# A change to a kernel

A Trainium2 kernel in raw Bass. Each change is traced through the code before it is run; then its result is given, and at the end why.

## The inputs

From the reference program:

~~~python
kernel_name = 'mk_recurrent_d4_jaxref_r8_c0a422'
~~~

The reference program's inputs, by name, type and shape:

~~~text
L0_attn_hidden_states: float32 [2, 1024, 128]
L0_attn_w_q: float32 [32, 128]
L0_attn_w_k: float32 [32, 128]
L0_attn_w_v: float32 [32, 128]
L0_attn_w_o: float32 [128, 32]
L0_attn_gate: float32 [1]
L0_attn_memory: float32 [32, 32]
L0_attn_memory_norm: float32 [32]
L0_ffn_cond: float32 [4, 512, 64]
L0_ffn_mask: float32 [4, 512]
L0_ffn_W_shared: float32 [128, 128]
L0_ffn_W_expert: float32 [128, 128]
L0_ffn_W_gate: float32 [128, 7]
L0_ffn_bias: float32 [128]
L1_attn_W_in: float32 [128, 512]
L1_attn_b_in: float32 [512]
L1_attn_W_xp: float32 [256, 64]
L1_attn_b_xp: float32 [64]
L1_attn_W_dt: float32 [256, 128]
L1_attn_b_dt: float32 [128]
L1_attn_W_out: float32 [256, 128]
L1_attn_b_out: float32 [128]
L1_attn_A_log: float32 [64]
L1_attn_D: float32 [128]
L1_ffn_norm_weight: float32 [128]
L1_ffn_router_w: float32 [8, 128]
L1_ffn_sw1: float32 [128, 512]
L1_ffn_sb1: float32 [512]
L1_ffn_sw2: float32 [512, 128]
L1_ffn_sb2: float32 [128]
L1_ffn_ew1: float32 [8, 128, 512]
L1_ffn_eb1: float32 [8, 512]
L1_ffn_ew2: float32 [8, 512, 128]
L1_ffn_eb2: float32 [8, 128]
L2_attn_w_G: float32 [8, 4, 128]
L2_attn_b_G: float32 [8, 4]
L2_attn_w_K: float32 [8, 64, 128]
L2_attn_w_V: float32 [8, 64, 128]
L2_attn_w_Q: float32 [8, 64, 128]
L2_attn_w_O: float32 [512, 128]
L2_attn_init_K_rec: float32 [4, 32, 64]
L2_attn_init_V_rec: float32 [4, 32, 64]
L2_ffn_W_r: float32 [128, 128]
L2_ffn_W_k: float32 [128, 128]
L2_ffn_W_v: float32 [128, 128]
L2_ffn_mu_r: float32 [128]
L2_ffn_mu_k: float32 [128]
L3_attn_w_qkv: float32 [192, 128]
L3_attn_w_out: float32 [128, 64]
L3_attn_b_out: float32 [128]
L3_ffn_router_w: float32 [16, 128]
L3_ffn_router_bias: float32 [16]
L3_ffn_up_proj: float32 [16, 128, 64]
L3_ffn_gate_proj: float32 [16, 128, 64]
L3_ffn_down_proj: float32 [16, 64, 128]
L3_ffn_sh_gate: float32 [128, 128]
L3_ffn_sh_up: float32 [128, 128]
L3_ffn_sh_down: float32 [128, 128]
~~~

## The kernel

This version passes the check below. Parts that the changes do not touch are left out, as marked.

~~~python
# ... lines 1 to 5 stand in the diff
ALU = mybir.AluOpType
ACT = mybir.ActivationFunctionType
AX = mybir.AxisListType
F32 = mybir.dt.float32
BF16 = mybir.dt.bfloat16
U32 = mybir.dt.uint32
B, T, D = 2, 1024, 128
P = 128
GT = 512
G = T // GT
# ... lines 16 to 19 left out
EPS = 1e-5
# ... lines 21 to 25 left out
HJ = H1 // P
NH, NE, L, DK = 8, 4, 32, 64
NB = T // L
GB = GT // L
E3, H3 = 16, 64
EP3 = E3 // 2
# ... lines 32 to 37 stand in the diff
         ("gate", 1)]
SMALL0 = [("mem", DM + 1), ("wo", D)]
PACK1 = [("win", 512), ("wdt", 2 * D), ("wxp", 2 * ST), ("wout", 2 * D), ("rw", E1), ("sw1", H1), ("sw2", HJ * D)]
BIAS1 = [("bin", 4), ("bdt", 1), ("bout", 1), ("dskip", 1), ("wn", 1), ("sb1", HJ), ("sb2", 1), ("eb1", E1 * HJ)]
# ... lines 42 to 46 left out
CONST = [("ident", P), ("center", P), ("mean", P), ("causal", P), ("ones", P), ("iota", E3)]
CONSTB = [("ident", P), ("above", P), ("sel_q", P), ("cage", NE * 2 * L), ("sel_p", EP3 * P), ("sel_e", NE),
          ("sel_he", NH * NE)]
def constants():
    k = np.arange(P)
    eye = np.eye(P, dtype=np.float32)
    c = dict(ident=eye, center=eye - np.float32(1 / D), mean=np.full((P, P), 1 / D, np.float32),
# ... lines 54 to 65 left out
    return (np.concatenate([c[n].astype(np.float32) for n, _ in CONST], 1),
            np.concatenate([b[n].astype(mybir.dt.np(BF16)) for n, _ in CONSTB], 1))
def columns(pack):
    at, out = 0, {}
# ... lines 70 to 73 left out
class Steps:
    def __init__(self, sem, reached):
        self.sem, self.count, self.reached = sem, 0, reached
    def step(self, *milestone, by=1):
        self.count += by
        if milestone:
            self.reached[milestone] = (self.sem.name, self.count)
        return self.sem, by
def four_layers(nc, known, x_in, cf, cb, p0, s0, p1, b1, s1, eb2, ew1, ew2, p2, bg, p3, wout3, out):
    reached = {}
    with ExitStack() as ctx:
        def sb(name, shape, dt=F32):
            return ctx.enter_context(nc.sbuf_tensor(name, shape, dt))
        sems = {}
        def sem(name):
            sems[name] = ctx.enter_context(nc.semaphore(name))
            return sems[name]
        def at(*milestone):
            name, value = known.get(milestone, ("next_x", 16))
            return sems[name], value
        def packed(tile, pack):
            where, _ = columns(pack)
# ... lines 96 to 109 left out
        W1 = packed(w1t, PACK1) | packed(w1b, BIAS1)
# ... lines 111 to 113 left out
        K, KB = packed(const, CONST), packed(constb, CONSTB)
        ident = K["ident"]
        center = K["center"]
        mean = K["mean"]
# ... lines 118 to 133 left out
        x0 = sb("x0", [P, T])
# ... lines 135 to 137 left out
        xn = [xn_a[:, 1:T + 1], xn_b[:, :], xn_a[:, 1:T + 1], xn_b[:, :]]
        sq = sb("sq", [P, 2, GT])
        rs = sb("rs", [P, 2, GT])
# ... lines 141 to 167 left out
        s1out = take([GT])
# ... lines 169 to 248 left out
        s3h = take([GT])
# ... lines 250 to 255 left out
        assert max(ends) <= ROOM, ends
        bank = [ctx.enter_context(nc.psum_tensor(f"bank{i}", [P, GT], F32)) for i in range(8)]
# ... lines 258 to 263 stand in the diff
        def gs(g):
            return slice(g * GT, (g + 1) * GT)
        def cs(c):
            return slice(c * CT, (c + 1) * CT)
        with nc.Block() as block:
            @block.sync
            def _(sp):
                xv = x_in.rearrange("b p t -> (b p) t")
                for name, pieces in (
                        ("first", ((const[:], cf), (x0[:], xv[0:P]), (w0t[:], p0), (w0s[:], s0), (w1b[:], b1),
                                   (w1s[:], s1), (w_bg[:], bg))),
                        ("one", ((w1t[:], p1), (w_eb2[:], eb2))),
                        ("experts", ((w_ew1[:], ew1), (w_ew2[:], ew2))),
                        ("three", ((w3t[:], p3), (w_out3[:], wout3)))):
# ... lines 278 to 283 stand in the diff
                pool.dma_start(w2t[:], p2).then_inc(ready["two"], 16)
                for tile, v in ((xn_a, 0.0), (vtok0, 1.0), (logit, -3e38), (state, 0.0)):
                    nc.gpsimd.memset(tile[:], v).then_inc(*once.step())
                pool.wait_ge(once.sem, once.count)
            @block.vector
            def _(dve):
                dve.wait_ge(ready["first"], 16 * 7)
                v = once_v
                def done():
                    dve.wait_ge(v.sem, v.count)
                nc.vector.tensor_scalar(half0[:], W0["bias"], 0.5, None, ALU.mult).then_inc(*v.step())
                nc.vector.tensor_scalar(half1[:, 0:4], W1["bin"], 0.5, None, ALU.mult).then_inc(*v.step())
                nc.vector.tensor_scalar(half1[:, 4:5], W1["sb2"], 0.5, None, ALU.mult).then_inc(*v.step())
                nc.vector.tensor_scalar(neg_bg[:], w_bg[:], -1.0, None, ALU.mult).then_inc(*v.step())
                nc.vector.tensor_reduce(flag[:, 2:3], W0["mnorm"], AX.X, ALU.add).then_inc(*v.step())
                done()
                nc.vector.tensor_scalar(flag[:, 2:3], flag[:, 2:3], EPS_MEM, None, ALU.is_ge).then_inc(*v.step())
                dve.wait_ge(once_a.sem, 1)
                nc.vector.tensor_scalar(flag[:, 3:4], flag[:, 3:4], 1.0, None, ALU.add).then_inc(*v.step())
                done()
                nc.vector.reciprocal(flag[:, 3:4], flag[:, 3:4]).then_inc(*v.step())
                done()
                nc.vector.tensor_tensor(flag[:, 1:2], flag[:, 3:4], flag[:, 2:3], ALU.mult).then_inc(*v.step())
# ... lines 307 to 322 stand in the diff
                    ov = out.rearrange("b p t -> (b p) t")
                    sp.wait_ge(*at("x", 1, G - 1))
                    sp.dma_start(x0[:], xv[bass.ds((B - 1 - b) * P, P)]).then_inc(next_x, 16)
                    for g in range(G):
                        sp.wait_ge(*at("x out", g))
                        sp.dma_start(ov[bass.ds(b * P, P), gs(g)], x[:, gs(g)]).then_inc(stores, 16)
                    sp.wait_ge(stores, 16 * G)
                    sp.wait_ge(next_x, 16)
                @block.tensor
                def _(pe):
                    now = [0]
                    growing = set()
                    def step(*m):
                        growing.discard(m)
                        return prog["tensor", now[0]].step(*m)
                    def fresh(ring, *job):
                        while True:
                            i = rings[ring][turn[ring] % 4]
                            turn[ring] += 1
                            if owner.get(i) not in growing:
                                break
                        if job[0] in ("ff", "s", "o3"):
                            growing.add(job)
                        if i in owner:
                            pe.wait_ge(*at(*owner[i], "read"))
                        owner[i] = job
                        reached[job + ("bank",)] = i
                        return bank[i]
# ... lines 351 to 358 stand in the diff
                        pe.wait_ge(*at("sq", l, g))
                        mm(fresh("quick", "var", l, g)[:], mean[:], sq[:, g]).then_inc(*step("var", l, g))
                    def head(l, g):
                        norm(l, g)
# ... lines 363 to 369 stand in the diff
                        for c in range(C):
                            i = mm(o[:, c * KVG:(c + 1) * KVG], xg[:, cs(c)], W0["wkvg"])
                        i.then_inc(*step("kvg0", g))
                        ff = fresh("slow", "ff", 0, g)
                        mm(ff[:], W0["wsh"], xg, stop=False)
# ... lines 375 to 379 left out
                        o = fresh("slow", "kv0", g)
# ... lines 381 to 394 left out
                        for c in range(C):
                            i = mm(ff[:, cs(c)], ysc[:, g, c], ident[:], start=False, stop=c == C - 1)
                        i.then_inc(*step("ff", 0, g))
# ... lines 398 to 415 left out
                        o = fresh("slow", "s", 0, g)
                        pe.wait_ge(*at("comb0", g))
                        mm(o[:], S0["wo"], comb0[:, g]).then_inc(*step("s", 0, g))
                    def layer1(g):
                        xg = xn[1][:, gs(g)]
                        o = fresh("quick", "rt1", g)
                        pe.wait_ge(*at("nm", g))
                        for c in range(C):
                            t = slice(g * GT + c * CT, g * GT + (c + 1) * CT)
                            i = mm(o[:, c * E1:(c + 1) * E1], nm[:, t], W1["rw"])
                        i.then_inc(*step("rt1", g))
                        pe.wait_ge(*at("xn", 1, g))
                        for j in range(4):
                            mm(fresh("quick", "xr", g, j)[:], W1["win"][:, cs(j)], xg).then_inc(*step("xr", g, j))
                        ff = fresh("slow", "ff", 1, g)
                        if g == 0:
                            pe.wait_ge(ready["experts"], 32)
                        def first(e):
                            for j in range(HJ):
                                w = W1["sw1"][:, cs(j)] if e == E1 else w_ew1[:, e, cs(j)]
                                mm(fresh("quick", "h1", g, e, j)[:], w, nm[:, gs(g)]).then_inc(*step("h1", g, e, j))
                        def second(e):
                            h = hid[:, e % 2]
                            if e == E1:
                                pe.wait_ge(*at("hid", g, e, 2))
                                pe.wait_ge(*at("hid", g, e, 3))
                                for j in range(HJ):
                                    i = mm(ff[:], W1["sw2"][:, cs(j)], h[:, j], start=False, stop=False)
                                i.then_inc(*step("eo", g, e))
                                return
                            o = fresh("slow", "eo", g, e)
# ... lines 447 to 453 left out
                        first(0)
                        o = fresh("quick", "dt", g)
                        pe.wait_ge(*at("xi", g, 1))
                        for j in range(2):
                            i = mm(o[:], W1["wdt"][:, cs(j)], xi[:, j, gs(g)], start=j == 0, stop=j == 1)
                        i.then_inc(*step("dt", g))
                        o = fresh("quick", "bx", g)
                        for j in range(2):
                            i = mm(o[0:ST], W1["wxp"][:, j * ST:(j + 1) * ST], xi[:, j, gs(g)], start=j == 0,
                                   stop=j == 1)
                        i.then_inc(*step("bx", g))
                        first(1)
                        coming = (1, 1) if g == 0 else (2, 0)
                        norm(*coming)
                        o = fresh("quick", "md", g)
                        pe.wait_ge(*at("delta", g))
                        mm(o[0:ST], mean[:, 0:ST], dab[:]).then_inc(*step("md", g))
                        second(0)
                        first(2)
                        variance(*coming)
# ... lines 474 to 476 left out
                        mm(o[:], ones[:], states[:, gs(g)]).then_inc(*step("ss", g))
# ... lines 478 to 482 left out
                        first(3)
                        pe.wait_ge(*at("cbt_s", g))
                        mm(ff[:], w_eb2[:], cbt1[:, g], stop=False)
# ... lines 486 to 488 left out
                        for j in range(2):
                            i = mm(o[:], W1["wout"][:, cs(j)], xi[:, j, gs(g)], start=j == 0, stop=j == 1)
                        i.then_inc(*step("wo1", g))
                        for e in range(4, E1 + 1):
                            first(e)
# ... lines 494 to 498 left out
                        for c in range(C):
                            i = mm(ff[:, cs(c)], acc[:, c], ident[:], start=False, stop=c == C - 1)
                        i.then_inc(*step("ff", 1, g))
                    def gates(g):
                        if g == 0:
                            pe.wait_ge(ready["two"], 32)
                        pe.wait_ge(*at("xn", 2, g))
                        mm(fresh("quick", "gt", g)[0:32], W2["wg"], xn[2][:, gs(g)]).then_inc(*step("gt", g))
                    def layer2_rec(g):
                        xg = xn[2][:, gs(g)]
# ... lines 509 to 609 left out
                    def entry3(g):
                        xg = xn[3][:, gs(g)]
                        if g == 0:
                            pe.wait_ge(ready["three"], 32)
                        pe.wait_ge(*at("xn", 3, g))
# ... lines 615 to 625 left out
                    def layer3(g):
# ... lines 627 to 660 left out
                        def first(k):
# ... lines 662 to 665 left out
                        def weights(k):
                            o = fresh("slow", "cb3", g, k)
                            pe.wait_ge(*at("ct3_s", g))
                            mm(o[:], sel_p[:, k], ct3[:, g]).then_inc(*step("cbb3", g, k))
                        def second(k):
                            pe.wait_ge(*at("hh3", g, k))
                            w = W3["shd"] if k == EP3 else W3["down"][:, cs(k)]
                            i = mm(ff[:], w, hh3[:, k % 3], start=k == EP3, stop=k == EP3 - 1)
                            i.then_inc(*(step("ff", 3, g) if k == EP3 - 1 else step("dn3", g, k)))
                        units = [EP3] + list(range(EP3))
                        entry = entry3(1)
                        for i in range(len(units) + 2):
                            if i < len(units):
                                first(units[i])
                            if i == 2:
                                ob = fresh("slow", "o3", g)
                                ff = fresh("slow", "ff", 3, g)
                                o = fresh("slow", "ct3", g)
# ... lines 684 to 686 left out
                                    j = nc.tensor.transpose(ct_out[:, cs(c)], cb3[:, g * C + c], identb[:])
                                j.then_inc(*step("ct3", g))
                            if g == 0 and i == 1:
# ... lines 690 to 695 stand in the diff
                                turned(i // 2)
                            if 2 <= i <= len(units):
                                weights(units[i - 1])
# ... lines 699 to 702 left out
                            if 6 <= i and g == 0:
                                next(entry, None)
                            if i == len(units):
# ... lines 706 to 708 left out
                                    j = nc.tensor.transpose(o[0:DK, cs(c)], ot3[:, g % 2, c], ident[:])
                                j.then_inc(*step("ob3", g))
# ... lines 711 to 723 stand in the diff
                        layer1(g)
                    now[0] = 2
                    for g in range(G):
# ... lines 727 to 729 left out
                    for g in range(G):
                        layer3(g)
                def psum(*job):
                    return bank[known.get(job + ("bank",), 0)]
                @block.scalar
                def _(act):
                    now = [0]
                    def step(*m):
                        return prog["scalar", now[0]].step(*m)
                    def after(*needs):
                        s = prog["scalar", now[0]]
                        if not s.count and now[0]:
                            s = prog["scalar", now[0] - 1]
                        if s.count:
                            act.wait_ge(s.sem, s.count)
                        for m in needs:
                            act.wait_ge(*at(*m))
                    def fn(o, i, f, bias=0.0, scale=1.0, **kw):
                        return nc.scalar.activation(o, i, f, bias=bias, scale=scale, **kw)
                    def square(l, g):
                        after(("xc", l, g), *([("xn", l - 1, g)] if l else []))
                        fn(sq[:, g], psum("xc", l, g)[:], ACT.Square).then_inc(*step("sq", l, g))
                    def logs(l, g):
                        after()
                        fn(called[:], mean[:, 0:1], ACT.Ln).then_inc(*step())
                        after(("var", l, g))
                        fn(rs[:, g], psum("var", l, g)[:], ACT.Ln, bias=EPS).then_inc(*step("var", l, g, "read"))
                        if l == 1:
                            fn(rs2[:], psum("var", l, g)[:], ACT.Ln, bias=EPS * EPS_RMS, scale=1 + EPS_RMS).then_inc(
                                *step())
                            reached[("var", l, g, "read")] = (s_now().sem.name, s_now().count)
                    def powers(l, g):
                        after()
                        fn(rs[:, g], rs[:, g], ACT.Exp, scale=-0.5).then_inc(*step("rs", l, g))
                        if l == 1:
                            fn(rs2[:], rs2[:], ACT.Exp, scale=-0.5).then_inc(*step("rs2", g))
                    def rsqrt(l, g):
                        logs(l, g)
                        powers(l, g)
                    def s_now():
                        return prog["scalar", now[0]]
                    def norm(l, g):
                        square(l, g)
                        rsqrt(l, g)
                    def gate(l, g, src, bias, *needs):
                        after(*needs, *([("x", l + 1, 0) if l < 3 else ("x out", 0)] if g else []))
                        fn(tz[:], src, ACT.Tanh, scale=0.5, bias=bias).then_inc(*step("tz", l, g))
                    def layer0(g):
                        after(("qk0", g))
                        qk = psum("qk0", g)[0:2 * DM]
                        fn(ek[:, g], qk, ACT.Relu, scale=-1.0).then_inc(*step())
                        after()
                        fn(ek[:, g], ek[:, g], ACT.Exp, scale=-1.0).then_inc(*step("ek", g))
                        yield
                        after(("kvg0", g))
                        kv = psum("kvg0", g)[:, 0:C * KVG].rearrange("p (c k) -> p c k", k=KVG)
                        fn(vtok0[:, g * C:(g + 1) * C, 0:DM], kv[:, :, DM:2 * DM], ACT.Copy).then_inc(
                            *step("vtok0", g))
                        fn(et[:, g], kv[:, :, 0:DM], ACT.Relu, scale=-1.0).then_inc(*step())
                        after()
                        fn(et[:, g], et[:, g], ACT.Exp, scale=-1.0).then_inc(*step("et", g))
                        yield
                        after(("gdiff", g))
                        fn(gw[:, g * C:(g + 1) * C, 1], gw[:, g * C:(g + 1) * C, 0], ACT.Exp).then_inc(
                            *step("gexp", g))
                        yield
                        after(("ff", 0, g))
                        fn(tz0[:, g], psum("ff", 0, g)[:], ACT.Tanh, scale=0.5, bias=half0[:]).then_inc(*step("tz", 0, g))
                        yield
                        after(("ct0", g))
                        fn(comb0[:, g], psum("ct0", g)[0:DM], ACT.Copy).then_inc(*step("comb0", g))
                        reached[("ct0", g, "read")] = reached[("comb0", g)]
                    def layer1(g):
                        def relus(e):
                            for j in range(1, HJ, 2):
# ... lines 805 to 810 left out
                                bias = W1["sb1"][:, j:j + 1] if e == E1 else W1["eb1"][:, e * HJ + j:e * HJ + j + 1]
                                fn(hid[:, e % 2, j], psum("h1", g, e, j)[:], ACT.Relu, bias=bias).then_inc(
# ... lines 813 to 815 left out
                        fn(pr[:, g * C:(g + 1) * C], psum("rt1", g)[:, 0:C * E1].rearrange(
                            "p (c k) -> p c k", k=E1), ACT.Exp, scale=-1.0).then_inc(*step("rt1", g, "read"))
                        for j in range(4):
                            after(("xr", g, j), *([("tx1", g, j - 2)] if j >= 2 else [("tx1", 0, j + 2)] if g else []))
                            fn(tx[:, j % 2], psum("xr", g, j)[:], ACT.Tanh, scale=0.5,
                               bias=half1[:, j:j + 1]).then_inc(*step("tx", g, j))
                        relus(0)
                        after(("dt", g))
                        fn(dab[:], psum("dt", g)[:], ACT.Abs, bias=W1["bdt"]).then_inc(*step("dabs", g))
                        after()
                        fn(dab[:], dab[:], ACT.Exp, scale=-1.0).then_inc(*step())
                        after()
                        fn(dab[:], dab[:], ACT.Ln, bias=1.0).then_inc(*step("dab", g))
                        after(("bx", g))
                        fn(bx[:, gs(g)], psum("bx", g)[0:ST], ACT.Identity, bias=S1["bxp"]).then_inc(
                            *step("bx", g, "read"))
                        fn(xd[:], xn[1][:, gs(g)], ACT.Identity, bias=W1["bout"], scale=W1["dskip"]).then_inc(
# ... lines 833 to 837 left out
                        fn(decay[:, gs(g)], psum("md", g)[0:ST], ACT.Exp, scale=neg_a[:]).then_inc(
# ... lines 839 to 853 left out
                    def gates(g):
                        after(("gt", g), *([("g3", 0)] if g else []))
                        fn(gfm[:, 0], psum("gt", g)[0:32], ACT.Exp, scale=-1.0, bias=neg_bg[:]).then_inc(
                            *step("gt", g, "read"))
                    def layer2_rec(g):
                        if g == 0:
                            after(("x", 2, 1))
                        def query(j):
                            after(("q2", g, j), *([("s2", 0, GB - 1)] if g else []))
                            for half in range(2):
                                fn(qf[:, :, 2 * j + half], psum("q2", g, j)[half * 64:half * 64 + 64].rearrange(
                                    "p (l q) -> p l q", q=L), ACT.Copy, scale=DK ** -0.5).then_inc(*step("qf", g, j))
                            reached[("q2", g, j, "read")] = reached[("qf", g, j)]
                        def decays(e):
                            after(("ga", g, e), *([("rec", 0, NE - 1)] if g else []))
                            fn(abc[:, e, :, 1:L + 1],
                               psum("ga", g, e)[:].rearrange("p (l c) -> p l c", c=L), ACT.Relu, scale=-1.0,
                               bias=1.0).then_inc(*step("abc", g, e))
# ... lines 872 to 891 left out
                    def layer2_att(g):
                        after(("r2", g))
                        fn(tr[:], psum("r2", g)[:], ACT.Tanh, scale=0.5).then_inc(*step("r2", g, "read"))
# ... lines 895 to 897 left out
                        fn(kr[:], kr[:], ACT.Square).then_inc(*step("kr", g))
# ... lines 899 to 904 left out
                        def probs(l):
# ... lines 906 to 911 left out
                            for hg in range(2):
                                fn(prob[:, l % 4, hg], psum("s2", g, l)[:, hg * 256:hg * 256 + 256], ACT.Exp,
                                   bias=smx[:, l % 4, hg:hg + 1],
# ... lines 915 to 926 left out
                        for l in range(GB + 4):
                            if l == 6:
                                after(("of", g), *([("x", 3, 0)] if g else []))
                                fn(tz[:], of[:], ACT.Tanh, scale=0.25).then_inc(*step("tz", 2, g))
# ... lines 931 to 938 left out
                    def entry3(g):
                        after(("qk3", g), *([("gkv", 1, NE * NH - 1)] if g == 0 else []))
                        fn(q3[:, gs(g)], psum("qk3", g)[0:DK], ACT.Copy, scale=DK ** -0.5).then_inc(*step())
                        fn(k3[:, gs(g)], psum("qk3", g)[DK:P], ACT.Copy).then_inc(*step("k3", g))
# ... lines 943 to 949 left out
                        fn(w3s[:, g * C:(g + 1) * C, 1], w3s[:, g * C:(g + 1) * C, 0], ACT.Exp).then_inc(
                            *step("gexp3", g))
                    def layer3(g):
                        def probs(c):
# ... lines 954 to 959 left out
                            for k in range(halves):
                                keys = min(GT, (n + 1) * CT - k * GT)
                                fn(p3b[:, n % 2, k * GT:k * GT + keys], psum("s3", n, k)[:, 0:keys], ACT.Exp,
                                   bias=sm3[:, n, 0:1], accum_out=sm3[:, n, 1 + k:2 + k]).then_inc(
# ... lines 964 to 974 left out
                        units = [EP3] + list(range(EP3))
# ... lines 976 to 978 left out
                        for i in range(len(units) + 2):
                            if i < len(units):
# ... lines 981 to 987 left out
                                fn(tg3[:, i % 2], psum("gate3", g, k)[:], ACT.Tanh, scale=0.5).then_inc(
# ... lines 989 to 993 left out
                                reached[("ct3", g, "read")] = reached[("ct3_s", g)]
                            if g == 0 and i == 1:
# ... lines 996 to 1001 stand in the diff
                                turned(i // 2)
                            if i >= 7 and g == 0:
                                next(ahead, None)
                            if i == len(units):
                                after(("ob3", g))
# ... lines 1007 to 1018 stand in the diff
                    now[0] = 2
                    for g in range(G):
# ... lines 1021 to 1023 left out
                    for g in range(G):
                        layer3(g)
                @block.vector
                def _(dve):
                    now = [0]
                    v = nc.vector
                    def step(*m):
                        return prog["vector", now[0]].step(*m)
                    def after(*needs):
                        s = prog["vector", now[0]]
                        if not s.count and now[0]:
                            s = prog["vector", now[0] - 1]
                        if s.count:
                            dve.wait_ge(s.sem, s.count)
                        for m in needs:
                            dve.wait_ge(*at(*m))
                    def norm(l, g):
                        after(("rs", l, g), *([("x", l, g)] if l else []))
                        v.tensor_tensor(xn[l][:, gs(g)], psum("xc", l, g)[:], rs[:, g], ALU.mult).then_inc(
                            *step("xn", l, g))
                        reached[("xc", l, g, "read")] = reached[("xn", l, g)]
                        if l == 1:
                            dve.wait_ge(*at("rs2", g))
                            v.scalar_tensor_tensor(nm[:, gs(g)], psum("xc", l, g)[:], W1["wn"], rs2[:], ALU.mult,
                                                   ALU.mult).then_inc(*step("nm", g))
                            reached[("xc", l, g, "read")] = reached[("nm", g)]
                    def add_up(l, g):
                        after()
                        v.tensor_tensor(x[:, gs(g)], (x if l else x0)[:, gs(g)], hz[:], ALU.add).then_inc(
                            *step(*(("x", l + 1, g) if l < 3 else ("x out", g))))
                    def finish(l, g, gated, scale):
                        after(("s", l, g))
                        v.scalar_tensor_tensor(hz[:], psum("s", l, g)[:], scale, gated, ALU.mult, ALU.mult).then_inc(
                            *step("s", l, g, "read"))
                        add_up(l, g)
                    def merge(l, g, half_s, bias):
                        after(("ff", l, g), ("tz", l, g))
                        v.scalar_tensor_tensor(hz[:], psum("ff", l, g)[:], bias, half_s, ALU.add, ALU.mult).then_inc(
                            *step("ff", l, g, "read"))
                        after()
                        v.scalar_tensor_tensor(hz[:], tz[:], 1.0, hz[:], ALU.add, ALU.mult).then_inc(*step())
                        add_up(l, g)
                    def layer0(g):
# ... lines 1067 to 1130 left out
                        v.tensor_scalar(gz0[:, g], psum("ff", 0, g)[:], W0["bias"], 0.5, ALU.add, ALU.mult).then_inc(
# ... lines 1132 to 1181 left out
                    def layer1(g):
                        def inner(j):
                            after(("tx1", g, j), *([("zp", 0)] if g and j >= 2 else []))
                            dst = xi[:, j, gs(g)] if j < 2 else sr[:, j - 2]
                            v.scalar_tensor_tensor(dst, psum("xr", g, j)[:], W1["bin"][:, j:j + 1], hx[:, j % 2], ALU.add,
                                                   ALU.mult).then_inc(*step("xi", g, j))
                            reached[("xr", g, j, "read")] = reached[("xi", g, j)]
                        def relus(e):
                            for j in range(0, HJ, 2):
# ... lines 1191 to 1196 left out
                                bias = W1["sb1"][:, j:j + 1] if e == E1 else W1["eb1"][:, e * HJ + j:e * HJ + j + 1]
                                v.tensor_scalar(hid[:, e % 2, j], psum("h1", g, e, j)[:], bias, 0.0, ALU.add,
# ... lines 1199 to 1211 left out
                        routing = route1(g)
                        for j in range(4):
                            inner(j)
# ... lines 1215 to 1220 stand in the diff
                            *step("dt", g, "read"))
                        relus(1)
                        after(("dab", g))
                        v.tensor_tensor(dab[:], dab[:], dpos[:], ALU.add).then_inc(*step("delta", g))
                        for _ in routing:
                            pass
                        after(("decay", g), ("bx", g, "read"))
                        v.tensor_tensor_scan(states[:, gs(g)], decay[:, gs(g)], bx[:, gs(g)],
# ... lines 1229 to 1233 left out
                        norm(*((1, 1) if g == 0 else (2, 0)))
                        relus(3)
                        after(("wo1", g), ("ssum", g))
                        v.tensor_tensor(s1out[:], psum("wo1", g)[:], ssum[:], ALU.mult).then_inc(
                            *step("wo1", g, "read"))
                        after(("xd", g))
                        v.tensor_tensor(s1out[:], s1out[:], xd[:], ALU.add).then_inc(*step())
                        after()
                        v.tensor_scalar(s1out[:], s1out[:], 0.5, None, ALU.mult).then_inc(*step("s", 1, g))
                        ahead = gates(0)
                        if g:
                            dve.wait_ge(ready["two"], 32)
                        for e in range(4, E1 + 1):
                            weigh(e - 2)
                            relus(e)
                            if g:
                                next(ahead, None)
                                next(ahead, None)
                                if e == E1:
# ... lines 1253 to 1259 stand in the diff
                        v.tensor_copy(rec[:, 0, 1:L + 1], init).then_inc(*step())
                        v.tensor_copy(rec[:, 1:NB + 1, 0], init).then_inc(*step())
# ... lines 1262 to 1285 left out
                    def shift(g):
                        after(*([("v2", 0)] if g else []))
                        now_, before = xn[2][:, gs(g)], xn_a[:, g * GT:(g + 1) * GT]
# ... lines 1289 to 1306 left out
                    def layer2_rec(g):
                        side = shift(g)
                        for n in range(NE * NH):
# ... lines 1310 to 1321 left out
                            v.tensor_tensor(xs[:, n % 3], psum("gb", g, n)[:], xn[2][:, gs(g)], ALU.mult).then_inc(
# ... lines 1323 to 1332 left out
                    def layer2_att(g):
# ... lines 1334 to 1355 left out
                        if g:
                            dve.wait_ge(ready["three"], 32)
                        for l in range(GB + 7):
                            if l >= 8 if g == 0 else l in (6, 7) or l >= 10:
                                next(ahead, None)
                            if l < GB:
                                maxima(l)
                            if 4 <= l <= 8:
                                next(side, None)
# ... lines 1365 to 1369 left out
                    def route3(g):
# ... lines 1371 to 1399 left out
                        yield
                        after()
# ... lines 1402 to 1407 stand in the diff
                            halves = (n + 4) // 4
                            for k in range(halves):
# ... lines 1410 to 1430 left out
                        def inner(i, k):
# ... lines 1432 to 1440 left out
                            elif g:
                                needs.append(("ff", 3, 0))
# ... lines 1443 to 1451 left out
                            reached[("cb3", g, k, "read")] = reached[("hh3", g, k)]
                        units = [EP3] + list(range(EP3))
# ... lines 1454 to 1466 stand in the diff
                                scaled()
                            if 2 <= i <= len(units):
                                weigh(units[i - 1])
                            for _ in range(ROUTE3_STEPS[g].get(i, 0)):
                                next(routing, None)
# ... lines 1472 to 1481 stand in the diff
                    for g in range(G):
                        layer1(g)
                    now[0] = 2
                    for g in range(G):
# ... lines 1486 to 1488 left out
                    for g in range(G):
                        layer3(g)
                @block.gpsimd
                def _(pool):
                    now = [1]
                    def step(*m):
                        return prog["gpsimd", now[0]].step(*m)
                    for g in range(G):
                        for j in range(4):
                            pool.wait_ge(*at("tx", g, j))
                            if j >= 2:
                                pool.wait_ge(*at("xi", g, j - 2))
                            elif g:
                                pool.wait_ge(*at("xi", 0, j + 2))
                            nc.gpsimd.tensor_scalar(hx[:, j % 2], tx[:, j % 2], 1.0, 0.5, ALU.add, ALU.mult).then_inc(
                                *step("tx1", g, j))
                        pool.wait_ge(*at("xi", g, 3))
                        pool.wait_ge(*at("bx", g))
                        nc.gpsimd.tensor_tensor(xi[:, 0, gs(g)], xi[:, 0, gs(g)], sr[:, 0], ALU.mult).then_inc(
                            *step())
                        nc.gpsimd.tensor_tensor(xi[:, 1, gs(g)], xi[:, 1, gs(g)], sr[:, 1], ALU.mult).then_inc(
                            *step("z", g))
                        reached[("zp", g)] = reached[("z", g)]
                    now[0] = 2
                    for g in range(G):
                        for l in range(GB):
                            pool.wait_ge(*at("rc2", g, l))
                            nc.gpsimd.tensor_tensor(prob[:, l % 4], prob[:, l % 4],
                                                    smx[:, l % 4, 4:6].rearrange("p (a b) -> p a b", b=1).to_broadcast(
                                                        [P, 2, 4 * 2 * L]), ALU.mult).then_inc(*step("prob", g, l))
            nc.all_engine_barrier()
            for name, s in sems.items():
                if not name.startswith(("once", "loaded")):
# ... lines 1522 to 1524 left out
def kernel(**inputs):
# ... lines 1526 to 1574 left out
    _, known = build({})
    nc, _ = build(known)
    r = run(nc, [given], core_ids=[0])
    return np.ascontiguousarray(r.results[0]["out_x"].transpose(0, 2, 1))
~~~

## The check

Each version is built for the chip and then run in the instruction-level simulator with its race detector on. The run must end, and the outputs must be finite and agree with the reference within bounds. A version can fail by a data race, a semaphore race, a deadlock, NaN or inf, wrong values, a read of memory that it has not written, or a refusal by the build. The simulator fills memory that was never written with NaN and refuses most reads of bytes that still belong to an earlier tile. The race detector takes semaphore waits and drains, with what follows from them, as order. Queue order serves between TensorE's matmuls and transposes, except in the row-tile case below; on another engine it does not order a compute instruction's write after an earlier compute instruction's read, whatever the distance. It also counts as data races, when nothing orders them, two engines on one PSUM bank and 32-partition quadrant, reads included; two matmuls from different row tiles of one tiling mode into one bank and quadrant; and two Pool instructions in which different Q7 cores both read or both write the same 16 partitions, the cores being counted from each operand's start partition. A wait on an engine's compute instruction covers its earlier compute instructions. Most reads of SBUF or PSUM bytes last written under another tensor's name are refused, padding included.

## Change 1, to the kernel above

~~~diff
--- before.py
+++ after.py
@@ -1,5 +1,4 @@
 from contextlib import ExitStack
-from itertools import zip_longest
 import numpy as np
 import concourse.bass as bass
 from concourse import mybir
@@ -32,6 +31,8 @@
 NEG = -1e30
 VT_JOBS = [[range(0, 8), range(8, 16), range(16, 17)], [range(17, 25), range(25, 33)]]
 ROUTE3_STEPS = [{6: 1, 7: 1, 9: 2, 10: 3}, {0: 3, 1: 4}]
+NORM0 = {3: 0, 6: 1}
+LAG = 2
 HID_UNDER = 4096
 ROOM = 24200
 PACK0 = [("wqk", 2 * DM), ("wkvg", KVG), ("wsh", D), ("wex", D), ("bias", 1), ("mnorm", DM),
@@ -258,6 +259,7 @@
         ready = {n: sem(f"loaded_{n}") for n in ("first", "one", "experts", "two", "three")}
         next_x, stores = sem("next_x"), sem("stores")
         once = Steps(sem("once"), reached)
+        once_p = Steps(sem("once_tensor"), reached)
         once_v, once_a = Steps(sem("once_vector"), reached), Steps(sem("once_scalar"), reached)
         prog = {(e, l): Steps(sem(f"l{l}_{e}"), reached) for l in range(4)
                 for e in ("tensor", "vector", "scalar", "gpsimd")}
@@ -278,6 +280,16 @@
                     for dst, src in pieces:
                         sp.dma_start(dst, src).then_inc(ready[name], 16)
                 sp.wait_ge(ready["first"], 16 * 7)
+            @block.tensor
+            def _(pe):
+                pe.wait_ge(ready["first"], 16 * 7)
+                for g in range(G):
+                    nc.tensor.matmul(bank[g][:], center[:], x0[:, gs(g)], start=True, stop=True).then_inc(
+                        *once_p.step("first xc", g))
+                for g in range(G):
+                    pe.wait_ge(*at("first sq", g))
+                    nc.tensor.matmul(bank[G + g][:], mean[:], sq[:, g], start=True, stop=True).then_inc(
+                        *once_p.step("first var", g))
             @block.gpsimd
             def _(pool):
                 pool.dma_start(constb[:], cb).then_inc(ready["two"], 16)
@@ -307,16 +319,37 @@
                 nc.vector.tensor_scalar(flag[:, 0:1], flag[:, 3:4], -1.0, 1.0, ALU.mult, ALU.add).then_inc(*v.step())
                 dve.wait_ge(once_a.sem, 2)
                 nc.vector.tensor_scalar(neg_a[:], neg_a[:], -1.0, None, ALU.mult).then_inc(*v.step())
+                dve.wait_ge(once.sem, 4)
+                for g in range(G):
+                    dve.wait_ge(*at("first rs", g))
+                    nc.vector.tensor_tensor(xn[0][:, gs(g)], bank[g][:], rs[:, g], ALU.mult).then_inc(*v.step())
             @block.scalar
             def _(act):
                 act.wait_ge(ready["first"], 16 * 7)
                 nc.scalar.activation(flag[:, 3:4], W0["gate"], ACT.Exp, scale=-1.0).then_inc(*once_a.step())
                 nc.scalar.activation(neg_a[:], S1["alog"], ACT.Exp).then_inc(*once_a.step())
+                for g in range(G):
+                    act.wait_ge(*at("first xc", g))
+                    nc.scalar.activation(sq[:, g], bank[g][:], ACT.Square).then_inc(*once_a.step("first sq", g))
+                for g in range(G):
+                    act.wait_ge(*at("first var", g))
+                    nc.scalar.activation(rs[:, g], bank[G + g][:], ACT.Ln, bias=EPS).then_inc(*once_a.step())
+                for g in range(G):
+                    act.wait_ge(once_a.sem, once_a.count)
+                    nc.scalar.activation(rs[:, g], rs[:, g], ACT.Exp, scale=-0.5).then_inc(*once_a.step("first rs", g))
         with nc.Fori(0, B) as b:
             with nc.Block(no_gpsimd_drain=True) as block:
                 rings = {"quick": [0, 1, 2, 3], "slow": [4, 5, 6, 7]}
                 turn = {"quick": 0, "slow": 0}
                 owner = {}
+                def staggered(layer):
+                    left, k = {g: layer(g) for g in range(G)}, 0
+                    while left:
+                        for g in list(left):
+                            if k >= LAG * g and next(left[g], "end") == "end":
+                                del left[g]
+                        yield k
+                        k += 1
                 @block.sync
                 def _(sp):
                     xv = x_in.rearrange("b p t -> (b p) t")
@@ -351,8 +384,7 @@
                     def mm(o, lhsT, rhs, start=True, stop=True):
                         return nc.tensor.matmul(o, lhsT, rhs, start=start, stop=stop, skip_group_check=True)
                     def norm(l, g):
-                        if l:
-                            pe.wait_ge(*at("x", l, g))
+                        pe.wait_ge(*at("x", l, g) if l else (next_x, 16))
                         src = x if l else x0
                         mm(fresh("slow", "xc", l, g)[:], center[:], src[:, gs(g)]).then_inc(*step("xc", l, g))
                     def variance(l, g):
@@ -363,7 +395,6 @@
                         variance(l, g)
                     def layer0(g):
                         xg = xn[0][:, gs(g)]
-                        pe.wait_ge(*at("xn", 0, g))
                         o = fresh("quick", "qk0", g)
                         mm(o[0:2 * DM], W0["wqk"], xg).then_inc(*step("qk0", g))
                         o = fresh("quick", "kvg0", g)
@@ -690,6 +721,10 @@
                                 norm(3, 1)
                             if g == 0 and i == 3:
                                 variance(3, 1)
+                            if g == 1 and i in NORM0:
+                                norm(0, NORM0[i])
+                            if g == 1 and i - 1 in NORM0:
+                                variance(0, NORM0[i - 1])
                             if i % 2 == 0 and i // 2 < C:
                                 score(i // 2)
                             if i % 2 == 1 and i // 2 < C:
@@ -711,13 +746,11 @@
                                 o = fresh("slow", "s", 3, g)
                                 pe.wait_ge(*at("o3_s", g))
                                 mm(o[:], w_out3[:], o3[:, g]).then_inc(*step("s", 3, g))
-                    for g in range(G):
-                        norm(0, g)
-                    for g in range(G):
-                        variance(0, g)
-                    for _ in zip_longest(*[layer0(g) for g in range(G)]):
-                        pass
-                    head(1, 0)
+                    for k in staggered(layer0):
+                        if k == 6:
+                            norm(1, 0)
+                        if k == 7:
+                            variance(1, 0)
                     now[0] = 1
                     pe.wait_ge(ready["one"], 32)
                     for g in range(G):
@@ -996,6 +1029,10 @@
                                 square(3, 1)
                             if g == 0 and i == 3:
                                 rsqrt(3, 1)
+                            if g == 1 and i in NORM0:
+                                square(0, NORM0[i])
+                            if g == 1 and i - 1 in NORM0:
+                                rsqrt(0, NORM0[i - 1])
                             if i % 2 == 0 and i // 2 < C:
                                 probs(i // 2)
                             if i % 2 == 1 and i // 2 < C:
@@ -1007,12 +1044,10 @@
                                 fn(o3[:, g], psum("ob3", g)[0:DK], ACT.Copy).then_inc(*step("o3_s", g))
                                 reached[("ob3", g, "read")] = reached[("o3_s", g)]
                         gate(3, g, psum("ff", 3, g)[:], 0.0, ("ff", 3, g))
-                    for stage in (square, logs, powers):
-                        for g in range(G):
-                            stage(0, g)
-                    for _ in zip_longest(*[layer0(g) for g in range(G)]):
-                        pass
-                    norm(1, 0)
+                    for k in staggered(layer0):
+                        if k == 5:
+                            square(1, 0)
+                    rsqrt(1, 0)
                     now[0] = 1
                     for g in range(G):
                         layer1(g)
@@ -1215,6 +1250,8 @@
                             if j < 3:
                                 next(routing)
                         relus(0)
+                        if g:
+                            merge(1, 0, s1out[:], W1["sb2"])
                         next(routing)
                         after(("dabs", g))
                         v.tensor_scalar(dpos[:], psum("dt", g)[:], W1["bdt"], 0.0, ALU.add, ALU.max).then_inc(
@@ -1253,7 +1290,8 @@
                                     for _ in ahead:
                                         pass
                         weigh(E1 - 1)
-                        merge(1, g, s1out[:], W1["sb2"])
+                        if g:
+                            merge(1, g, s1out[:], W1["sb2"])
                     def chains():
                         after(("s", 1, 1))
                         init = W2["init"].rearrange("p (l e) -> p l e", e=NE)
@@ -1402,6 +1440,13 @@
                         v.tensor_tensor(cb3[:, cc, 32:48], cr3[:, cc], cb3[:, cc, 16:32], ALU.subtract).then_inc(
                             *step("cb3", g))
                     routing = route3(1)
+                    def centered(l, g):
+                        after(("sq", l, g))
+                        v.tensor_copy(xn[l][:, gs(g)], psum("xc", l, g)[:]).then_inc(*step("xc", l, g, "read"))
+                    def scaled_norm(l, g):
+                        after(("rs", l, g))
+                        v.tensor_tensor(xn[l][:, gs(g)], xn[l][:, gs(g)], rs[:, g], ALU.mult).then_inc(
+                            *step("xn", l, g))
                     def layer3(g):
                         def maxima(c):
                             n = g * C + c
@@ -1454,13 +1499,16 @@
                         for i in range(len(units) + 2):
                             if i < len(units):
                                 inner(i, units[i])
+                            if i == 0 and g:
+                                merge(3, 0, s3h[:], 0.0)
                             if i == 1 and g == 0:
-                                after(("sq", 3, 1))
-                                v.tensor_copy(xn[3][:, gs(1)], psum("xc", 3, 1)[:]).then_inc(*step("xc", 3, 1, "read"))
+                                centered(3, 1)
                             if i == 5 and g == 0:
-                                after(("rs", 3, 1))
-                                v.tensor_tensor(xn[3][:, gs(1)], xn[3][:, gs(1)], rs[:, 1], ALU.mult).then_inc(
-                                    *step("xn", 3, 1))
+                                scaled_norm(3, 1)
+                            if g == 1 and i in NORM0:
+                                centered(0, NORM0[i])
+                            if g == 1 and i - 2 in NORM0:
+                                scaled_norm(0, NORM0[i - 2])
                             if i % 2 == 0 and i // 2 < C:
                                 maxima(i // 2)
                             if i == len(units):
@@ -1472,10 +1520,9 @@
                         after(("s", 3, g))
                         v.tensor_scalar(s3h[:], psum("s", 3, g)[:], W3["bout"], 0.5, ALU.add, ALU.mult).then_inc(
                             *step("s", 3, g, "read"))
-                        merge(3, g, s3h[:], 0.0)
-                    for g in range(G):
-                        norm(0, g)
-                    for _ in zip_longest(*[layer0(g) for g in range(G)]):
+                        if g:
+                            merge(3, g, s3h[:], 0.0)
+                    for _ in staggered(layer0):
                         pass
                     norm(1, 0)
                     now[0] = 1
~~~

### Trace

1. Diff, hunk by hunk.
- `zip_longest` import goes; `NORM0 = {3: 0, 6: 1}` and `LAG = 2` arrive; a semaphore `once_tensor` arrives.
- Setup Tensor block: matmuls into banks 0, 1 (from `x0`) and 2, 3 (from `sq`).
- Setup Vector and Scalar blocks: Square, Ln and Exp into `sq` and `rs`, then a product into `xn[0]`.
- A generator `staggered(layer)` runs group g from trip `LAG * g`.
- PE: `norm` at l = 0 waits on `next_x`; `layer0` loses its wait on `("xn", 0, g)`; in `layer3(1)`, `norm(0, ·)` and `variance(0, ·)` come at i = 3, 4, 6, 7; the start of the body loses its layer-0 norm; `norm(1, 0)` and `variance(1, 0)` are placed at k = 6 and 7.
- Scalar: `square(0, ·)` and `rsqrt(0, ·)` at the same i; the start loses the stages of layer 0; `square(1, 0)` comes at k = 5.
- Vector: `merge(1, 0, ...)` moves into `layer1(1)`, `merge(3, 0, ...)` into `layer3(1)`; helpers `centered` and `scaled_norm`, used for layer 0 at i = 3, 5, 6, 8; the start loses `norm(0, g)`.

2. Setup, first batch. PE waits `ready["first"]` at 112, which covers `const` and `x0`. PE writes bank 0 and steps `("first xc", 0)`; Scalar waits for it, writes `sq[:, 0]` and steps `("first sq", 0)`; PE waits and writes bank 2; Scalar reads it with Ln, waits on its own count, then Exp steps `("first rs", 0)`. Vector waits for that before reading bank 0 and `rs`. Scalar's earlier read of bank 0 is covered by the same wait.
   Does Pool's memset of `xn_a` collide with the Vector write? Pool steps `once` four times and Vector does `dve.wait_ge(once.sem, 4)`; all four are covered. These products use `v.step()` without a milestone, so setup puts no `("xn", 0, g)` into `reached`. That matters below.

3. Semaphore clears: `once_tensor` begins with "once", so it is outside the clearing at the end of each batch, as `once_vector` is. The setup blocks run once. This closes.

4. `x0` in `layer3(1)`. SP loads the next batch after `at("x", 1, G - 1)`, and PE now waits `(next_x, 16)` before `norm(0, 0)`. The load waits on no layer-3 work, so it is no cycle. Vector's last read of `x0` is the `add_up` that makes `("x", 1, 1)`, which the load follows.

5. `xn[0]` shares `xn_a` with `xn[2]`. Could `centered(0, 0)` overwrite an operand still being read? It waits `("sq", 0, 0)`; that Scalar instruction waits `("xc", 0, 0)`, a PE increment after all layer-2 matmuls. A wait on an engine's compute instruction covers its earlier compute instructions, so PE and Scalar readers are done; Vector's own come under `after`'s wait on its count. Closed.

6. Slow ring in `layer3(1)`: at i = 2 PE takes banks for o3 and ff, both `growing`, then ct3, then cb3 of unit 0. At i = 3 `fresh("slow", "xc", 0, 0)` skips the growing two and takes ct3's bank, whose reader `ct3_s` was already awaited by `weights`. At i = 4 `weights` takes the xc bank and waits for `("xc", 0, 0, "read")`, supplied by `centered(0, 0)` at i = 3 on Vector. No cycle shows there. The bank of `ff(3, 0)` may be wanted at i = 2; `merge(3, 0)` on Vector stands at i = 0. That also closes.

7. The moved `merge(1, 0)`: PE's `ff = fresh("slow", "ff", 1, 1)` comes before `first(0)`, while Vector reads `ff(1, 0)` only after `relus(0)`, which needs `first(0)`. If the ring hands out the bank of `ff(1, 0)` here, that is a cycle. The ring position depends on allocations in omitted lines and on `E1`; it stays undecided.

8. Which waits name `("xn", 0, g)`? PE's wait was removed. Another one remains, untouched by the diff, in Scalar's `square`:
   `after(("xc", l, g), *([("xn", l - 1, g)] if l else []))`.
   For l = 1, g = 0 this waits on `("xc", 1, 0)` and `("xn", 0, 0)`.
   What does `at("xn", 0, 0)` mean now? `step(*milestone)` stores `(sem.name, count)` where the milestone is stepped. Formerly that was `norm(0, g)` at the start of the body, on `l0_vector`. Now the only printed step with this milestone is `scaled_norm(0, 0)`, through `*step("xn", l, g)`, at i = 5 of `layer3(1)`. There `now[0]` has at least reached 2, so `prog["vector", now[0]]` is a later layer's semaphore, not `l0_vector`. The final build uses the complete map (`_, known = build({})`, then `build(known)`), so the wait on Scalar names that late semaphore and its late count.

9. Run of the first batch. Scalar executes `staggered(layer0)`: at k = 0, 1 group 0 only; from k = 2 group 1 too. At k = 5 it issues `square(1, 0)` and waits for the late Vector count. That semaphore starts at zero, and setup increments only `once_*` semaphores, so no left-over value can satisfy it in the first batch.
   Can Vector reach `scaled_norm(0, 0)` without Scalar? Vector must first pass `norm(1, 0)`, which does `after(("rs", 1, 0), ...)`. `("rs", 1, 0)` comes from `rsqrt(1, 0)`, which stands behind the blocked `square(1, 0)` in Scalar's instruction stream. Vector therefore waits on Scalar and Scalar on Vector. PE joins them: `variance(1, 0)` waits `("sq", 1, 0)`, which never arrives.
   Could a skipped line redefine the milestone? The printed `scaled_norm` steps it late in program order and would override an earlier entry, since `reached[milestone]` is assigned at each step; only an unseen later reassignment could change it. The cycle holds whatever the timing.

10. `square(1, 1)` carries the same fault through `("xn", 0, 1)`, stepped at i = 8 of `layer3(1)`; it is never reached.

11. Weighing: the setup norm, the `xn_a` reuse and the layer-3 bank rotation close. Step 7 is only a possible cycle. Step 9 is certain on every schedule and met in layer 0 of the first batch, before either merge. The forecast is a hang: Scalar in `square(1, 0)` waiting for a Vector milestone that this change moved to the end of the same batch.

Verdict before the run: it deadlocks (chance of passing: 4 in 100).

### Result

The version deadlocked.

~~~text
DeadlockException: Deadlock detected!
simulate(): machine quiescent with 10 timeline(s) still parked — deadlock:
  Core 0: DVE waits for PE, PE waits for ACT, ACT waits for DVE.
  The program has branches, so an instruction said to be still to come may never run.
  Core 0: DVE is stuck at I-3176 (TensorScalarPtr, kernel.py:1091): l0_tensor (Sem111) is 18 and must be >= 20. PE I-191 (Matmult, kernel.py:385) adds 1 on each pass of its loop, and PE is stuck in that loop at I-296; 19 more instructions would add to it.
  Core 0: PE is stuck at I-296 (EventSemaphore, just before kernel.py:385): l0_scalar (Sem113) is 15 and must be >= 16. ACT I-2087 (Activation, kernel.py:781) adds 1 on each pass of its loop, and ACT is stuck in that loop at I-2125; 21 more instructions would add to it.
  Core 0: ACT is stuck at I-2125 (Activation, kernel.py:781): l3_vector (Sem124) is 0 and must be >= 87. DVE I-4287 (TensorScalarPtr, kernel.py:1478) would add 1, but comes 651 instructions after I-3176, where DVE is stuck; 109 more instructions would add to it.
  Core 0: PL is stuck at I-4594 (TensorScalarPtr, kernel.py:1550): l1_scalar (Sem117) is 0 and must be >= 2. ACT I-2140 (Activation, kernel.py:
~~~

## Trying a fix

Steps 8 and 9 hold: ACT's wait for `l3_vector` at 87 in `square(1, 0)` is the moved `("xn", 0, 0)`; PE needs ACT's 16th count. DVE stops earlier, at `l0_tensor` 20. Layer 1 must drop this wait; `("xc", 1, g)` already follows Vector's last read of `rs`.

~~~diff
--- before.py
+++ after.py
@@ -781,5 +781,5 @@
                         return nc.scalar.activation(o, i, f, bias=bias, scale=scale, **kw)
                     def square(l, g):
-                        after(("xc", l, g), *([("xn", l - 1, g)] if l else []))
+                        after(("xc", l, g), *([("xn", l - 1, g)] if l > 1 else []))
                         fn(sq[:, g], psum("xc", l, g)[:], ACT.Square).then_inc(*step("sq", l, g))
                     def logs(l, g):
~~~

Both layer-1 squares lose the backward wait. Vector's layer-0 products lie before the body's start, in setup or in the batch before, so `rs` stays ordered; `sq` is safe because `("xc", 1, g)` follows the earlier variance matmul on PE. Step 7's bank for `ff(1, 1)` is the main remaining risk, since a second cycle may have been hidden there; a left-out wait for `("xn", 0, g)` is a smaller one. A pass is more likely than not. Chance of passing: 74 in 100.

The patched version deadlocked.

~~~text
DeadlockException: Deadlock detected!
simulate(): machine quiescent with 17 timeline(s) still parked — deadlock:
  core 0 I-2278: parked on SemWait { wait: SyncWait { sync_type: semaphore, id: 115, ant_name: Some("l1_tensor"), wait_mode: sem_ge_imm, wait_value: Some(66), wait_reg: None }, receive_overhead_ns: 4 }
  core 0 I-3401: parked on SemWait { wait: SyncWait { sync_type: semaphore, id: 115, ant_name: Some("l1_tensor"), wait_mode: sem_ge_imm, wait_value: Some(65), wait_reg: None }, receive_overhead_ns: 11 }
  core 0 I-4619: parked on SemWait { wait: SyncWait { sync_type: semaphore, id: 115, ant_name: Some("l1_tensor"), wait_mode: sem_ge_imm, wait_value: Some(70), wait_reg: None }, receive_overhead_ns: 35 }
  core 0 I-4620: parked on DeviceAcquire { device: Engine { engine: Pool, component: WAIT_STAGE }, role: OTHER, parts: DeviceParts { mask: 65535, mode: 0 } }
[cut]
~~~

### A second try, on top of the first

The first fault is gone: no printed wait names `l3_vector`, and the run has reached layer 1. Now the cycle left open in step 7 shows. Three waits on `l1_tensor` stand at 65, 66 and 70; the message is cut. If `layer1(0)` makes 59 steps, then `rt1` is 60, `xr` 61 to 64, `h1(1, 0)` 65 to 68, `dt` 69 and `bx` 70. That fits Vector and Scalar in `relus(0)` and Pool at `("bx", 1)`. PE is then likely held between 64 and 65, at `fresh("slow", "ff", 1, 1)`, by `("ff", 1, 0, "read")`. The moved `merge(1, 0, ...)` supplies it only behind `relus(0)`. The merge must precede `relus(0)`; its `ff` and `tz` need nothing from `first(0)`. `merge(3, 0, ...)` stands before the i = 2 allocation.

~~~diff
--- before.py
+++ after.py
@@ -1250,7 +1250,7 @@
                             if j < 3:
                                 next(routing)
-                        relus(0)
                         if g:
                             merge(1, 0, s1out[:], W1["sb2"])
+                        relus(0)
                         next(routing)
                         after(("dabs", g))
~~~

PE issues all four `xr` products before asking for the bank, so Vector can finish `inner(j)` and the merge, which frees it; `first(0)` then feeds `relus(0)`. The merge keeps its own waits, and `s1out` is rewritten only later. The move adds no step and no space. Left to fear are the left-out bank requests of `layer3(1)` before its i = 0 merge, and a race around the layer-0 norm placed there, neither of which has been run yet. Chance of passing: 80 in 100.

The patched version passed the check.

The pass bears out both edits in the simulator; the patched version was not run on a chip. It cures both deadlocks without undoing the change: both merges stay in the next group. Vector gives up doing `relus(0)` ahead of the merge. "Steps 8 and 9 hold" is too broad: step 8 holds, but two statements of step 9 do not, as the hindsight below says. The 59 steps and the shared bank were guesses at left-out lines; the pass fits them but prints no bank.

## Why change 1 failed

`at()` resolves a milestone to wherever the final map steps it. `square(l, g)` was safe while the start-of-body `norm(0, g)` stepped `("xn", 0, g)` on `l0_vector`. With only `scaled_norm(0, g)` left to step it, the same call names an event at the end of the batch. Vector stops in layer 0, behind PE, before it could reach that event.

The second fault follows from `fresh()`: a bank that has an owner makes PE wait for that owner's `"read"`. Before the change, `merge(1, 0, ...)` stood at the end of `layer1(0)` on Vector, ahead of anything that needs `first(0)` of group 1. Moved behind `relus(0)` of group 1, it stood behind Vector's wait for products that PE issues only after the `ff` allocation. That this allocation gets the bank of `ff(1, 0)` rests on left-out lines, but the second run and the pass after the move agree with it.

A chip would hang too: the Trainium skill's page on debugging hangs lists unsatisfiable semaphore waits as a cause. Not run.

The trace in hindsight. Step 8 decided the first hang. Step 9 has the right blocked wait but two false statements. "setup increments only `once_*` semaphores": the DMAs there also raise `ready[...]`, the `loaded_*` ones; `l3_vector` is still 0. "Vector therefore waits on Scalar": the message has Vector waiting for PE, before `norm(1, 0)`; the cycle is Vector, PE, Scalar. The result settles the doubt about an unseen reassignment. Step 7 left its bank cycle undecided; it was the likely second fault, hidden by the first, and in the patched version the merge stands ahead of `relus(0)`.

To carry over. When a producer moves to the end of a loop body for the next pass, search every engine for waits on its milestone, including the removed block's other consumers, and check which step that milestone now resolves to. When a read that frees a bank moves later, check that nothing ahead of it needs work issued after that bank's next allocation.
